# A change to a kernel

A Trainium2 kernel in raw Bass. Each change is traced through the code before it is run; then its result is given, and at the end why.

## The inputs

The reference program's inputs, by name, type and shape:

~~~text
L0_attn_x: float32 [8, 512, 256]
L0_attn_w_down_q: float32 [128, 256]
L0_attn_w_down_kv: float32 [128, 256]
L0_attn_w_up_q: float32 [1024, 128]
L0_attn_w_up_k: float32 [1024, 128]
L0_attn_w_up_v: float32 [1024, 128]
L0_attn_w_out: float32 [256, 1024]
L0_attn_ln_scale: float32 [256]
L0_attn_ln_bias: float32 [256]
L0_ffn_w1: float32 [1024, 256]
L0_ffn_b1: float32 [1024]
L0_ffn_w2: float32 [256, 1024]
L0_ffn_b2: float32 [256]
L1_attn_Wq: float32 [256, 256]
L1_attn_Wk: float32 [256, 256]
L1_attn_Wv: float32 [256, 256]
L1_attn_Wo: float32 [256, 256]
L1_ffn_Wg: float32 [256, 8]
L1_ffn_bg: float32 [8]
L1_ffn_W1: float32 [8, 256, 1024]
L1_ffn_b1: float32 [8, 1024]
L1_ffn_W2: float32 [8, 1024, 256]
L1_ffn_b2: float32 [8, 256]
~~~

## The kernel

This version passes the check below. Parts that the changes do not touch are left out, as marked.

~~~python
from contextlib import ExitStack
import numpy as np
import concourse.bass as bass
from concourse import mybir
F32 = mybir.dt.float32
F32R = mybir.dt.float32r
ALU = mybir.AluOpType
ACT = mybir.ActivationFunctionType
AX = mybir.AxisListType
P = 128
B, S, D = 8, 512, 256
T = B * S
NT = S // P
KC = D // P
H0, DH = 16, 64
NP = H0 // 2
FF = 1024
MC = FF // P
H1, DE = 16, 16
NE = 8
TT = T // P
# ... lines 22 to 28 stand in the diff
CHUNK = WIDE // CHUNKS
PIECES = 8
PIECE = WIDE // PIECES
EPS = 1e-5
SCALE = 1.0 / 8.0
WORKERS = 4
PE, DVE, ACTE, POOL = range(WORKERS)
class Stage:
    def __init__(self, nc, ctx, name):
        self.nc, self.ctx, self.name = nc, ctx, name
        self.cleared = []
        self.arrived = self.lasting("arrived")
        self.go = [self.lasting(f"go{i}") for i in range(WORKERS)]
    def sb(self, name, shape, dt=F32):
        return self.ctx.enter_context(self.nc.sbuf_tensor(f"{self.name}_{name}", shape, dt))
    def bank(self, name, shape=(P, 512)):
        return self.ctx.enter_context(self.nc.psum_tensor(f"{self.name}_{name}", list(shape), F32))
    def lasting(self, name):
        return self.ctx.enter_context(self.nc.semaphore(f"{self.name}_{name}"))
    def sem(self, name):
        s = self.lasting(name)
        self.cleared.append(s)
        return s
    def meet(self, eng, worker):
        eng.sem_inc(self.arrived, 1)
        eng.wait_ge(self.go[worker], 1)
        eng.sem_clear(self.go[worker])
    def lead(self, eng, workers=WORKERS):
        eng.wait_ge(self.arrived, workers)
        for s in self.cleared:
            eng.sem_clear(s)
        eng.sem_clear(self.arrived)
        for go in self.go[:workers]:
            eng.sem_inc(go, 1)
# ... lines 63 to 67 left out
    sem, n = done
# ... lines 69 to 88 left out
def tokens(ap, b):
    return ap[bass.ds(b * S, S), :].rearrange("(t p) d -> p t d", p=P)
def latent(ap, b):
    return ap[bass.ds(b * P, P), :].rearrange("p (i s) -> p i s", i=4)
def stage_f(nc, x, w1_rows, w1_t, w2_t, b1, b2, wd_t, ln_sb, ident_d, part, latents):
    with ExitStack() as ctx:
        st = Stage(nc, ctx, "f")
        sb, bank = st.sb, st.bank
        spent = []
        def sem(name):
            spent.append(st.lasting(name))
            return spent[-1]
        ident = sb("ident", [P, P])
        ones = sb("ones", [P, P])
        b1_c = sb("b1_c", [P, MC])
# ... lines 104 to 114 left out
        x_t = [sb(f"x_t{i}", [P, NT, D]) for i in range(2)]
# ... lines 116 to 137 left out
        with ExitStack() as early:
            def raw(name, shape):
                return early.enter_context(nc.sbuf_tensor(f"f_{name}", shape, F32))
            w2s, w2abs = raw("w2s", [P, MC, D]), raw("w2abs", [P, MC, D])
            w1r, w1s = raw("w1r", [P, MC, D]), raw("w1s", [P, KC, FF])
# ... lines 143 to 149 left out
        x_in = [sem(f"x_in{i}") for i in range(2)]
        w1s_in = [sem(f"w1s_in{i}") for i in range(2)]
        w1r_in = [sem(f"w1r_in{i}") for i in range(2)]
        b1_in = sem("b1_in")
# ... lines 154 to 203 left out
        with nc.Block() as block:
            @block.sync
            def _(sp):
                half = FF // 2
                rows = w1_rows.rearrange("(m p) d -> p m d", p=P)
                turned = w1_t.rearrange("(c p) f -> p c f", p=P)
                sp.dma_start(x_t[0][:], tokens(x, 0)).then_inc(x_in[0], 16)
                sp.dma_start(ident[:], ident_d).then_inc(ident_in, 16)
                sp.dma_start(w1s[:, :, 0:half], turned[:, :, 0:half]).then_inc(w1s_in[0], 16)
                sp.dma_start(w1r[:, 0:MC // 2, :], rows[:, 0:MC // 2, :]).then_inc(w1r_in[0], 16)
                sp.dma_start(b1_c[:], b1).then_inc(b1_in, 16)
# ... lines 215 to 217 left out
                sp.dma_start(w1r[:, MC // 2:, :], rows[:, MC // 2:, :]).then_inc(w1r_in[1], 16)
                sp.dma_start(x_t[1][:], tokens(x, 1)).then_inc(x_in[1], 16)
# ... lines 220 to 222 left out
                def load(b):
                    sp.wait_ge(sum_done, b - 1)
                    sp.dma_start(x_t[b % 2][:], tokens(x, b)).then_inc(x_in[b % 2], 16)
# ... lines 226 to 249 left out
            def _(pool):
                def spread_base(b):
# ... lines 252 to 256 left out
                    for t in range(NT):
                        nc.gpsimd.tensor_scalar(diag[:, t, :], ident[:], rstd2[:, 1, t:t + 1], None,
# ... lines 259 to 262 left out
                    nc.gpsimd.tensor_tensor(base[b % RB][:], x_t[b % 2][:], xn[b % 2][:],
# ... lines 264 to 298 left out
            def _(act):
# ... lines 300 to 302 left out
                def x_high(b):
                    for c in range(KC):
                        act.wait_ge(xT_done, KC * b + c + 1)
                        nc.scalar.copy(xT_hi[b % 2][:, c, :], pT[c][:]).then_inc(xT_hi_done, 1)
# ... lines 307 to 321 left out
                x_high(0)
                act.wait_ge(b1_in, 16)
                for b in range(B):
                    for m in range(MC):
# ... lines 326 to 334 left out
                        for dst in (g[:, k % RG, :], g_hi[b % 2][:, m, :]):
                            nc.scalar.activation(dst, pU[k % 3][:], ACT.Gelu, bias=b1_c[:, m:m + 1],
# ... lines 337 to 347 left out
                        if b + 1 < B:
                            if m == 0:
                                roots(b + 1)
                            if m == 4:
                                x_high(b + 1)
# ... lines 353 to 360 left out
            def _(dve):
                def moments(b):
                    dve.wait_ge(x_in[b % 2], 16 * (b // 2 + 1))
                    for t in range(NT):
                        nc.vector.bn_stats(stats[:, t, :], x_t[b % 2][:, t, :]).then_inc(norm, 1)
# ... lines 366 to 376 left out
                def normalise(b):
# ... lines 378 to 387 left out
                    for t in range(NT):
                        nc.vector.tensor_scalar(xn[b % 2][:, t, :], x_t[b % 2][:, t, :], rstd2[:, 0, t:t + 1],
# ... lines 390 to 466 left out
            def _(pe):
                def transposes(b):
                    pe.wait_ge(norm, normed(b, XN))
                    if b:
                        pe.wait_ge(cols_done, b)
                    for c in range(KC):
                        for t in range(NT):
                            last = nc.tensor.transpose(pT[c][:, t * P:(t + 1) * P],
                                                       xn[b % 2][:, t, c * P:(c + 1) * P], ident[:])
                        last.then_inc(xT_done, 1)
# ... lines 477 to 561 left out
def stage_a(nc, spent, wq_t, wk_t, wv_t, wo_t, rope_c, rope_s, neg_blocks_d, ident_d, one_row_d, part, latents, inverses, x1):
    with ExitStack() as ctx:
        st = Stage(nc, ctx, "a")
        sb, sem = st.sb, st.lasting
        ident = sb("ident", [P, P])
# ... lines 567 to 573 left out
        w_hi = {n: sb(f"w{n}_hi", [P, f], F32R) for n, (_, f) in names.items()}
        w_lo = {n: sb(f"w{n}_lo", [P, f], F32R) for n, (_, f) in names.items()}
# ... lines 576 to 578 left out
        raw_in = {n: sem(f"raw_{n}_in") for n in names}
# ... lines 580 to 588 left out
        w_lo_done = sem("w_lo_done")
# ... lines 590 to 612 left out
        raw = {n: sb(f"raw_{n}", [P, f]) for n, (_, f) in names.items()}
        x_t = sb("x_t", [P, NT, D])
# ... lines 615 to 667 left out
        def wait_filled(eng, *what):
            n = rounds[what]
            eng.wait_ge(round_done[n % 2], n // 2 + 1)
            return pG[n % 2], round_read[n % 2]
        def wait_read(eng, *what):
            n = rounds[what]
            eng.wait_ge(round_read[n % 2], n // 2 + 1)
        with nc.Block() as block:
            @block.sync
            def _(sp):
# ... lines 678 to 681 left out
                def part_for(b):
                    if b >= 1:
                        sp.wait_ge(stored, 16 * b)
                    sp.dma_start(x_t[:], tokens(part, b)).then_inc(part_in, 16)
                def store(b):
# ... lines 687 to 690 left out
                    sp.dma_start(tokens(x1, b), x_t[:]).then_inc(stored, 16)
# ... lines 692 to 708 left out
                def raw_for(n):
                    sp.dma_start(raw[n][:], names[n][0]).then_inc(raw_in[n], 16)
# ... lines 711 to 716 left out
                for dst, src in ((ident, ident_d), (neg_blocks, neg_blocks_d)):
# ... lines 718 to 741 left out
            def _(pe):
# ... lines 743 to 765 left out
                def scores(u, t):
                    pair, done = begin("max", u, t)
                    pe.wait_ge(qk_hi_done, u + 1)
                    for h in range(2):
                        rows = slice(64 * h, 64 * h + 64)
                        last = nc.tensor.matmul(pair[:, h, :], qk_hi[rows, u % RQ, 0, t * P:(t + 1) * P],
                                                qk_hi[rows, u % RQ, 1, :], start=True, stop=True)
                    last.then_inc(done, 1)
                def transpose_maxima(u):
                    pair, done = begin("neg", u)
                    wait_read(pe, "max", u, NT - 1)
                    nc.tensor.transpose(pair[:, 0, 0:P], row_max[:, u % 2, :, :].rearrange("p h d -> p (h d)"),
                                        ident[:]).then_inc(done, 1)
                def shifted(u, t):
# ... lines 780 to 786 left out
                    for i, (k, q) in enumerate(((lo, hi), (hi, lo), (hi, hi))):
                        for h in range(2):
                            rows = slice(64 * h, 64 * h + 64)
                            nc.tensor.matmul(pT[:, h, :], k[rows, 1, ks], q[rows, 0, :], start=(i == 0), stop=False)
                    if t == 0:
                        wait_read(pe, "neg", u)
                    for h in range(2):
                        rows = slice(64 * h, 64 * h + 64)
                        last = nc.tensor.matmul(pT[:, h, :], ones[rows, :], neg_max[rows, u % 2, :, :],
# ... lines 796 to 846 left out
                pe.wait_ge(w_lo_done, 2)
                for u in (0, 1):
                    queries_and_keys(u)
                pe.wait_ge(w_lo_done, 3)
# ... lines 851 to 884 left out
            def _(dve):
# ... lines 886 to 916 left out
                def add_out(b, t):
                    pair, read = wait_filled(dve, "out", b, t)
                    dve.wait_ge(part_in, 16 * (b + 1))
                    nc.vector.tensor_tensor(x_t[:, t, :], pair[:, 0, 0:D], x_t[:, t, :], ALU.add).then_inc(read, 1)
                for s in spent:
                    dve.sem_clear(s)
                for i, n in enumerate(names):
                    dve.wait_ge(w_split, i + 1)
                    nc.vector.tensor_tensor(w_lo[n][:], raw[n][:], w_hi[n][:], ALU.subtract).then_inc(w_lo_done, 1)
# ... lines 926 to 958 left out
                for t in range(NT):
                    dve.wait_ge(last_out, t + 1)
                    nc.vector.tensor_tensor(x_t[:, t, :], last_bank[t], x_t[:, t, :], ALU.add).then_inc(last_added, 1)
            @block.scalar
            def _(act):
# ... lines 964 to 968 left out
                def values(b, half, i):
# ... lines 970 to 977 left out
                    act.sem_inc(read, 1)
# ... lines 979 to 983 left out
                for n in names:
                    act.wait_ge(raw_in[n], 16)
                    nc.scalar.copy(w_hi[n][:], raw[n][:]).then_inc(w_split, 1)
# ... lines 987 to 1005 left out
            def _(pool):
# ... lines 1007 to 1049 left out
def stage_b(nc, wq_t, wk_t, wvg_t, wo_t, bg, own2_d, causal_d, blocks_d, before_d, ident_d,
            lower_d, ids_d, starts_d, thresholds_d, weights, x1, out, dens, invs, rows, dispatch):
    with ExitStack() as ctx:
        st = Stage(nc, ctx, "b")
        sb, sem = st.sb, st.lasting
        ident = dispatch.ident
        own2 = sb("own2", [P, 2])
        causal = sb("causal", [P, P])
        blocks = sb("blocks", [P, 8, CL])
        before = sb("before", [P, NE, NE])
        bg_row = sb("bg_row", [P, NE])
        wo = sb("wo", [P, 4, D])
# ... lines 1062 to 1068 stand in the diff
        xm = sb("xm", [P, RM, NT, DW])
        stats = sb("stats", [P, NT, 6])
        mean_var = sb("mean_var", [P, NT, 2])
        small = sb("small", [P, 4, NT])
        xT_hi = sb("xT_hi", [P, KC, S], F32R)
        xT_lo = sb("xT_lo", [P, KC, S], F32R)
        ex = sb("ex", [P, NC1, S])
        qT = sb("qT", [P, 2, NC1, S])
        kT = sb("kT", [P, 2, NC1, S])
        q_own = dispatch.own
        k_nat = sb("k_nat", [P, 2, NT - 1, D])
        v = sb("v", [P, 2, NT, H1, CL])
        a = dispatch.scores
# ... lines 1082 to 1103 left out
        pad = sb("pad", [P, TB, DW])
        thresholds = sb("thresholds", [P, NE, MAX_TRIPS - 1])
        above = sb("above", [P, NE, MAX_TRIPS - 1])
        n_trips = sb("n_trips", [P, NE])
        counts = sb("counts", [P, NE], mybir.dt.int32)
        trips, rest, late = dispatch.trips, dispatch.rest, dispatch.late
# ... lines 1110 to 1118 left out
        w_lo_done = sem("w_lo_done")
# ... lines 1120 to 1122 left out
        x_in = [sem(f"x_in{i}") for i in range(RX)]
# ... lines 1124 to 1138 left out
        den_in = sem("den_in")
        inv_step = sem("inv_step")
        inv_out = sem("inv_out")
        inv_in = sem("inv_in")
        norm_done = sem("norm_done")
        gate_step = sem("gate_step")
        gate_exp = sem("gate_exp")
        prior_step = sem("prior_step")
        slot_step = sem("slot_step")
# ... lines 1148 to 1153 stand in the diff
        stored = [sem(f"stored{i}") for i in range(RX)]
        GATE, SLOT = 12, 9
        rounds = {}
        def number(*what):
            rounds[what] = len(rounds)
        def number_slot(b, t):
            for c in range(NC1):
                if t < 3:
                    number("xqk"[t], b, c)
# ... lines 1163 to 1178 left out
        def wait_filled(eng, *what):
            n = rounds[what]
            eng.wait_ge(round_done[n % 2], n // 2 + 1)
            return pG[n % 2], round_read[n % 2]
        def wait_read(eng, *what):
            n = rounds[what]
            eng.wait_ge(round_read[n % 2], n // 2 + 1)
        with nc.Block() as block:
            @block.sync
            def _(sp):
                def load(b):
                    if b >= RX:
                        sp.wait_ge(stored[b % RX], 16 * (b // RX))
                    sp.dma_start(x_t[:, b % RX, :, :], tokens(x1, b)).then_inc(x_in[b % RX], 16)
                def invert(b):
                    sp.wait_ge(o_out, NT * (b + 1))
                    sp.dma_start(dens[b % 2, :, :], o[16:P:32, b % 2, :, :].rearrange("j g q -> j (g q)")).then_inc(den_out, 16)
                    sp.wait_ge(den_out, 16 * (b + 1))
                    sp.dma_start(den[:], dens[b % 2, :, :].rearrange("j (r e) -> (j r) e", e=64)).then_inc(den_in, 16)
                    sp.wait_ge(inv_step, 2 * b + 2)
                    sp.dma_start(invs[b % 2, :, :].rearrange("j (r e) -> (j r) e", e=64), den[:]).then_inc(inv_out, 16)
                    sp.wait_ge(inv_out, 16 * (b + 1))
                    if b >= 1:
                        sp.wait_ge(norm_done, NT * b)
# ... lines 1203 to 1208 stand in the diff
                load(0)
                sp.dma_start(ident[:], ident_d).then_inc(ident_in, 16)
                for i, (n, (src, _)) in enumerate(names.items()):
                    sp.dma_start(raw[n][:], src).then_inc(raw_in[i], 16)
                later = ((own2, own2_d), (causal, causal_d), (blocks, blocks_d), (before, before_d), (bg_row, bg), (wo, wo_t),
                         (lower, lower_d), (ids, ids_d), (starts, starts_d), (thresholds, thresholds_d))
                for dst, src in later:
                    sp.dma_start(dst[:], src).then_inc(loaded, 16)
                load(1)
                sp.dma_start(dispatch.raw[:], weights[0:P, :]).then_inc(dispatched, 16)
                for b in range(B + 1):
                    if b + 2 < B:
                        load(b + 2)
                    if b >= 1:
# ... lines 1223 to 1232 stand in the diff
            def _(pe):
                def begin(*what):
                    n = rounds[what]
                    if n >= 2:
                        pe.wait_ge(round_read[n % 2], n // 2)
                    return pG[n % 2], round_done[n % 2]
                def transpose_x(b, c):
                    bank, done = begin("x", b, c)
                    pe.wait_ge(ln_step, LN_ALL * (b + 1))
                    for t in range(NT):
                        last = nc.tensor.transpose(bank[:, t * P:(t + 1) * P], xm[:, b % RM, t, c * P:(c + 1) * P], ident[:])
# ... lines 1244 to 1260 left out
                def transpose_k(b, c):
                    bank, done = begin("k_nat", b, c)
                    wait_read(pe, "k", b, c)
                    for t in range(NT - 1):
                        last = nc.tensor.transpose(bank[:, t * P:(t + 1) * P], kT[:, b % 2, c, t * P:(t + 1) * P], ident[:])
                    last.then_inc(done, 1)
                def scores(b, t):
                    n = NT * b + t
                    ts = slice(t * P, (t + 1) * P)
                    for c in range(NC1):
# ... lines 1271 to 1275 left out
                        for i in range(4):
                            rows = slice(32 * i, 32 * i + 32)
                            last = nc.tensor.matmul(pA[:, i, 2 * P * c:2 * P * (c + 1)].rearrange("p (o q) -> p o q", o=2),
                                                    kT[rows, b % 2, c, ts], q_own[rows, b % 2, c, :, ts],
# ... lines 1280 to 1345 left out
                for t in range(NT):
                    if t >= 1:
                        pe.wait_ge(w_lo_done, t)
# ... lines 1349 to 1368 left out
            def _(dve):
                def norm_variance(b):
                    dve.wait_ge(x_in[b % RX], 16 * (b // RX + 1))
                    for t in range(NT):
                        nc.vector.bn_stats(stats[:, t, :], x_t[:, b % RX, t, :]).then_inc(ln_step, 1)
# ... lines 1374 to 1378 left out
                def norm(b):
                    if b >= RM:
                        dve.wait_ge(sent[b % RM], 32 * NT * (b // RM))
                        wait_read(dve, "x", b - RM, NC1 - 1)
# ... lines 1383 to 1389 left out
                    for t in range(NT):
                        nc.vector.tensor_scalar(xm[:, b % RM, t, 0:D], x_t[:, b % RX, t, :], rstd[:, t:t + 1],
# ... lines 1392 to 1434 left out
                def add_out(b, t):
                    bank, read = wait_filled(dve, "out", b, t)
                    nc.vector.tensor_tensor(x_t[:, b % RX, t, :], bank[:, 0:D], x_t[:, b % RX, t, :],
# ... lines 1438 to 1471 left out
                def count_tiles():
                    wait_read(dve, "rank", B - 1)
                    nc.vector.tensor_copy(counts[:], ranks[:, NT, :]).then_inc(counted, 1)
                    nc.vector.tensor_tensor(above[:], ranks[:, NT, :].unsqueeze(2).to_broadcast([P, NE, MAX_TRIPS - 1]),
                                            thresholds[:], ALU.is_gt).then_inc(counted, 1)
# ... lines 1477 to 1479 left out
                    nc.vector.tensor_scalar(trips[:], n_trips[:], 1.0, None, ALU.add).then_inc(counted, 1)
                    nc.vector.tensor_scalar(rest[:], n_trips[:], 1.0, float(CHUNKS - 1), ALU.add, ALU.min).then_inc(counted, 1)
                    nc.vector.tensor_scalar(late[:], n_trips[:], float(PIECES // 2), float(PIECES // 2 - 1), ALU.mult,
# ... lines 1483 to 1494 left out
                for i, n in enumerate(names):
                    dve.wait_ge(w_split, i + 1)
                    nc.vector.tensor_tensor(w_lo[n][:], raw[n][:], w_hi[n][:], ALU.subtract).then_inc(w_lo_done, 1)
# ... lines 1498 to 1529 left out
            def _(act):
# ... lines 1531 to 1533 left out
                def x_high(b, c):
                    bank, _ = wait_filled(act, "x", b, c)
                    if b >= 1:
                        wait_filled(act, "v", b - 1, NT - 1)
                    nc.scalar.copy(xT_hi[:, c, :], bank[:]).then_inc(xT_hi_done, 1)
                def exponential(w, b, c):
                    bank, _ = wait_filled(act, w, b, c)
# ... lines 1541 to 1575 left out
                def make(b, t):
                    for c in range(NC1):
                        if t == 0:
                            x_high(b, c)
                        elif t < 3:
                            exponential("xqk"[t], b, c)
                    if t == 3:
                        for i in range(NT):
                            values(b, i)
                        for c in range(NC1):
                            keys(b, c)
                        gate_exponential(b)
                def end_experts():
                    act.wait_ge(counted, 6)
# ... lines 1590 to 1597 stand in the diff
                    nc.scalar.copy(w_hi[n][:], raw[n][:]).then_inc(w_split, 1)
                act.wait_ge(fills, 2)
                for t in range(NT):
                    make(0, t)
                norm_root(1)
                for b in range(B):
                    for t in range(NT):
                        if t == 2:
                            take_ranks(b)
# ... lines 1607 to 1613 left out
                for i in range(CHUNKS):
                    part_ = slice(i * CHUNK, (i + 1) * CHUNK)
                    nc.scalar.copy(dispatch.w_hi[:, part_], dispatch.raw[:, part_]).then_inc(first_hi, 1)
                end_experts()
            @block.gpsimd
            def _(pool):
                for dst, value in ((v, 1.0), (inv_rows, 0.0), (ones, 1.0), (pad, 0.0)):
                    nc.gpsimd.memset(dst[:], value).then_inc(fills, 1)
                nc.gpsimd.memset(xm[:, :, :, D:DW], 0.0).then_inc(fills, 1)
# ... lines 1623 to 1650 left out
                def find_slots(b):
                    wait_read(pool, "rank", b)
                    if b >= 2:
                        pool.wait_ge(sent[(b - 2) % RM], 32 * NT * ((b - 2) // RM + 1))
# ... lines 1655 to 1664 left out
                    nc.gpsimd.tensor_copy(xm[:, b % RM, :, D:D + 1], ids[:, NT * b:NT * b + NT].unsqueeze(2)).then_inc(slot_step, 1)
                    pool.wait_ge(slot_step, SLOT * b + SLOT)
                def send(b, t):
                    for i in range(2):
                        pool.indirect_dma_start(out=rows,
                                                out_offset=bass.IndirectOffsetOnAxis(ap=slots[:, b % 2, i, t:t + 1], axis=0),
                                                in_=xm[:, b % RM, t, :], in_offset=None).then_inc(sent[b % RM], 16)
                nc.gpsimd.tensor_scalar(pad[:, :, D:D + 1], ids[:, 0:TB].unsqueeze(2), float(T), None, ALU.add).then_inc(fills, 1)
# ... lines 1673 to 1690 left out
                for i in range(CHUNKS):
                    part_ = slice(i * CHUNK, (i + 1) * CHUNK)
                    pool.wait_ge(first_hi, i + 1)
                    nc.gpsimd.tensor_tensor(dispatch.w_lo[:, part_], dispatch.raw[:, part_], dispatch.w_hi[:, part_],
                                            ALU.subtract).then_inc(first_lo, 1)
                pool.wait_ge(first_lo, CHUNKS)
                for i in range(RM):
                    pool.wait_ge(sent[i], 32 * NT * ((B - 1 - i) // RM + 1))
def stage_c(nc, weights, b1, b2, rows, out, dispatch):
    with ExitStack() as ctx:
        st = Stage(nc, ctx, "c")
        sb, sem = st.sb, st.lasting
        ident, trips, rest, late = dispatch.ident, dispatch.trips, dispatch.rest, dispatch.late
        RW = 3
        w_hi = [dispatch.w_hi] + [sb(f"w_hi{i}", [P, WIDE], F32R) for i in range(1, RW)]
        w_lo = [dispatch.w_lo] + [sb(f"w_lo{i}", [P, WIDE], F32R) for i in range(1, RW)]
        raw = [dispatch.raw] + [sb(f"raw{i}", [P, WIDE]) for i in range(1, RW)]
        b1_c = sb("b1_c", [P, NE, MC])
        b2_row = sb("b2_row", [P, NE, D])
        RH, LAG = 4, 3
        x_t = sb("x_t", [P, TB, DW])
        xT_hi = sb("xT_hi", [P, KC, TILE], F32R)
        xT_lo = sb("xT_lo", [P, KC, TILE], F32R)
        h = sb("h", [P, RH, TILE])
        h_hi = sb("h_hi", [P, RH, TILE], F32R)
        h_lo = sb("h_lo", [P, RH, TILE], F32R)
        y = sb("y", [P, TB, D])
        ids_f = sb("ids_f", [P, TB])
        ids = sb("ids", [P, TB], mybir.dt.int32)
        pX = [st.bank(f"pX{c}", (P, TILE)) for c in range(KC)]
        pU = [st.bank(f"pU{i}", (P, TILE)) for i in range(RH)]
        pY = [st.bank(f"pY{t}", (P, D)) for t in range(TB)]
        b1_in = sem("b1_in")
        b2_in = sem("b2_in")
        raw_in = [sem(f"raw_in{i}") for i in range(RW)]
# ... lines 1726 to 1734 stand in the diff
        xT_hi_done = sem("xT_hi_done")
        xT_lo_done = sem("xT_lo_done")
        up_done = [sem(f"up_done{i}") for i in range(RH)]
        relu_done = [sem(f"relu_done{i}") for i in range(RH)]
        h_lo_done = [sem(f"h_lo_done{i}") for i in range(RH)]
        down_done = sem("down_done")
        y_done = sem("y_done")
        y_free = sem("y_free")
        y_sent = sem("y_sent")
# ... lines 1744 to 1750 stand in the diff
            eng.dma_start(raw[e % RW][:], weights[e * P:(e + 1) * P, :]).then_inc(raw_in[e % RW], 16)
        def seen(eng, s, n):
            eng.wait_ge(s, n)
            eng.sem_clear(s)
        def wait_split(eng, e):
# ... lines 1756 to 1762 stand in the diff
            return e >= 1 and e + 2 < NE
        def piece(e, i, k):
            return e % RW, bass.ds((i % 2) * (WIDE // 2) + k * PIECE, PIECE)
        with nc.Block() as block:
            @block.sync
            def _(sp):
# ... lines 1769 to 1790 stand in the diff
                        last = product(nc, pU[m % RH][:], w_hi[w][:, c * FF + m * P:c * FF + (m + 1) * P],
                                       w_lo[w][:, c * FF + m * P:c * FF + (m + 1) * P], xT_hi[:, c, :],
                                       xT_lo[:, c, :], c == 0, c == KC - 1)
                    last.then_inc(up_done[m % RH], 1)
                def down(w, m):
                    seen(pe, h_lo_done[m % RH], 1)
                    cols = slice(KC * FF + m * D, KC * FF + (m + 1) * D)
                    for t in range(TB):
                        ts = slice(t * P, (t + 1) * P)
                        last = product(nc, pY[t][:], h_hi[:, m % RH, ts], h_lo[:, m % RH, ts], w_hi[w][:, cols],
# ... lines 1801 to 1807 stand in the diff
                    with pe.Fori(0, tiles_of(pe, e)):
                        seen(pe, xT_lo_done, KC)
                        for m in range(MC):
                            up(w, m)
# ... lines 1812 to 1835 stand in the diff
                        wait_raw(act, e + 2)
                    with act.Fori(0, tiles_of(act, e)) as i:
                        for m in range(MC):
                            seen(act, up_done[m % RH], 1)
                            for dst in (h, h_hi):
                                nc.scalar.activation(dst[:, m % RH, :], pU[m % RH][:], ACT.Relu,
                                                     bias=b1_c[:, e, m:m + 1]).then_inc(relu_done[m % RH], 1)
                            if by_engines(e) and not m % 2:
                                cast(e + 2, i, m // 2)
                        x_high()
            @block.vector
            def _(dve):
                def x_low():
                    for c in range(KC):
                        dve.wait_ge(xT_hi_done, c + 1)
                        if c == KC - 1:
                            dve.sem_clear(xT_hi_done)
                        nc.vector.tensor_tensor(xT_lo[:, c, :], pX[c][:], xT_hi[:, c, :],
                                                ALU.subtract).then_inc(xT_lo_done, 1)
                def split_low(e, i, k):
                    w, at = piece(e, i, k)
# ... lines 1857 to 1862 stand in the diff
                            seen(dve, relu_done[m % RH], 2)
                            nc.vector.tensor_tensor(h_lo[:, m % RH, :], h[:, m % RH, :], h_hi[:, m % RH, :],
                                                    ALU.subtract).then_inc(h_lo_done[m % RH], 1)
                            if by_engines(e) and m % 2 and m < MC - 1:
                                split_low(e + 2, i, m // 2)
                        x_low()
                        if by_engines(e):
                            split_low(e + 2, i, PIECES // 2 - 1)
                            seen(dve, low_done, PIECES // 2)
                        dve.wait_ge(b2_in, 16)
                        seen(dve, y_free, 1)
                        for t in range(TB):
                            dve.wait_ge(down_done, t + 1)
                            if t == TB - 1:
                                dve.sem_clear(down_done)
                            nc.vector.tensor_tensor(y[:, t, :], pY[t][:], b2_row[:, e, :], ALU.add).then_inc(y_done, 1)
                    if by_engines(e):
                        dve.sem_inc(tile_splits, 1)
            @block.gpsimd
            def _(pool):
                def split_high(e, at, wide=CHUNK):
                    w, part = e % RW, bass.ds(at, wide)
                    nc.gpsimd.tensor_copy(w_hi[w][:, part], raw[w][:, part]).then_inc(w_step, 1)
                def split_low(e, at, wide=CHUNK):
                    w, part = e % RW, bass.ds(at, wide)
                    seen(pool, w_step, 1)
                    nc.gpsimd.tensor_tensor(w_lo[w][:, part], raw[w][:, part], w_hi[w][:, part],
                                            ALU.subtract).then_inc(w_step, 1)
                    seen(pool, w_step, 1)
                def load_ids(at):
                    pool.dma_start(ids_f[:], rows[bass.ds(at, TILE), D:D + 1].rearrange("(t p) o -> p (t o)", p=P),
                                   allow_slow_non_contiguous=True).then_inc(ids_in, 16)
                def send():
# ... lines 1896 to 1898 left out
                    seen(pool, ids_done, 1)
                    for t in range(TB):
                        if t == TB - 1:
                            seen(pool, y_done, TB)
                        pool.indirect_dma_start(out=out, out_offset=bass.IndirectOffsetOnAxis(ap=ids[:, t:t + 1], axis=0),
                                                in_=y[:, t, :], in_offset=None, compute_op=ALU.add).then_inc(y_sent, 16)
                def settle():
                    pool.wait_ge(y_sent, 16 * TB)
                    for s in (ids_in, y_sent):
# ... lines 1908 to 1914 stand in the diff
                    split_low(1, k * CHUNK)
# ... lines 1916 to 1941 stand in the diff
    c, s = np.cos(freqs), np.sin(freqs)
    return (np.ascontiguousarray(np.concatenate([c, c, c, c])).astype(np.float32),
            np.ascontiguousarray(np.concatenate([s, -s, s, -s])).astype(np.float32))
def neg_blocks():
    m = np.zeros((P, NT, P), np.float32)
    for h in range(2):
        for t in range(NT):
            m[DH * h + t, t, :] = -1.0
    return m
def one_rows():
    m = np.zeros((P, GROUP, P), np.float32)
# ... lines 1953 to 1958 stand in the diff
    for g in range(4):
        for j in range(4):
            h = 8 * (g // 2) + 2 * j + g % 2
            w[j, :DE, g, :] = m[DE * h:DE * h + DE]
    return w.reshape(P, 4, m.shape[1])
def lay_out(a):
    even, odd = np.arange(0, DH, 2), np.arange(1, DH, 2)
    rows = (DH * np.arange(H0)[:, None] + np.concatenate([even, odd])[None]).ravel()
    by_chunk = lambda m: m.reshape(-1, P, m.shape[-1]).transpose(1, 0, 2).reshape(P, -1)
    down = np.stack([a["L0_attn_w_down_q"], a["L0_attn_w_down_kv"]])
    cos, sin = rope_tables()
    return {
        "x": a["L0_attn_x"].reshape(T, D),
        "w1_rows": a["L0_ffn_w1"],
        "w1_t": a["L0_ffn_w1"].T,
        "w2_t": a["L0_ffn_w2"].T,
        "b1": a["L0_ffn_b1"].reshape(MC, P).T,
        "b2": np.broadcast_to(a["L0_ffn_b2"], (P, D)),
        "ident_d": np.eye(P, dtype=np.float32),
        "wd_t": down.reshape(2, P, KC, P).transpose(3, 2, 0, 1).reshape(P, -1),
        "wq_t": a["L0_attn_w_up_q"][rows].T,
        "wk_t": a["L0_attn_w_up_k"][rows].T,
        "wv_t": a["L0_attn_w_up_v"].T,
        "wo_t": by_chunk(a["L0_attn_w_out"].T),
        "ln_sb": np.stack([a["L0_attn_ln_scale"].reshape(KC, P), a["L0_attn_ln_bias"].reshape(KC, P)]).transpose(2, 0, 1),
# ... lines 1984 to 1987 left out
        "l1_wq": by_chunk(a["L1_attn_Wq"].T),
        "l1_wk": by_chunk(a["L1_attn_Wk"].T),
        "l1_wvg": by_chunk(np.concatenate([a["L1_attn_Wv"].T, a["L1_ffn_Wg"]], 1)),
        "l1_wo": by_group(a["L1_attn_Wo"].T),
        "bg": np.broadcast_to(a["L1_ffn_bg"], (P, NE)),
        "own2_d": np.repeat(np.tile(np.eye(2, dtype=np.float32), (4, 1)), DE, axis=0),
        "causal_d": np.triu(np.ones((P, P), np.float32)),
        "blocks_d": np.repeat(np.repeat(np.eye(8, dtype=np.float32), DE, axis=0)[:, :, None], CL, axis=2),
        "weights": np.concatenate([
            a["L1_ffn_W1"].reshape(NE, KC, P, FF).transpose(0, 2, 1, 3).reshape(NE, P, -1),
            a["L1_ffn_W2"].reshape(NE, MC, P, D).transpose(0, 2, 1, 3).reshape(NE, P, -1)], 2).reshape(NE * P, WIDE),
        "e_b1": a["L1_ffn_b1"].reshape(NE, MC, P).transpose(2, 0, 1),
# ... lines 2000 to 2006 stand in the diff
class Dispatch:
    def __init__(self, nc, ctx):
        def sb(name, shape, dt=F32):
            return ctx.enter_context(nc.sbuf_tensor(f"d_{name}", shape, dt))
        self.ident = sb("ident", [P, P])
        self.trips = sb("trips", [P, NE], mybir.dt.int32)
        self.rest = sb("rest", [P, NE], mybir.dt.int32)
        self.late = sb("late", [P, NE], mybir.dt.int32)
        self.raw = sb("raw", [P, WIDE])
        with ExitStack() as early:
            self.scores = early.enter_context(nc.sbuf_tensor("d_scores", [P, 2, 4, NC1, 2, P], F32))
# ... lines 2018 to 2023 stand in the diff
    def of(names):
        return [aps[n] for n in names.split()]
    spent = stage_f(nc, *of("x w1_rows w1_t w2_t b1 b2 wd_t ln_sb ident_d part latents"))
    stage_a(nc, spent, *of("wq_t wk_t wv_t wo_t rope_c rope_s neg_blocks ident_d one_row part latents inverses x1"))
    with ExitStack() as ctx:
        dispatch = Dispatch(nc, ctx)
        stage_b(nc, *of("l1_wq l1_wk l1_wvg l1_wo bg own2_d causal_d blocks_d before_d ident_d lower_d ids starts "
                        "thresholds weights x1 out dens invs rows"), dispatch)
        stage_c(nc, *of("weights e_b1 e_b2 rows out"), dispatch)
def kernel(**inputs):
    import concourse.bacc as bacc
    from concourse.bass_utils import run_bass_kernel_spmd
    arrays = {n: np.ascontiguousarray(v) for n, v in lay_out({k: np.asarray(v) for k, v in inputs.items()}).items()}
    nc = bacc.Bacc("TRN2", target_bir_lowering=False, num_devices=1)
    aps = {n: nc.dram_tensor(f"in_{n}", a.shape, F32, kind="ExternalInput").ap() for n, a in arrays.items()}
    for n, shape in SCRATCH.items():
        aps[n] = nc.dram_tensor(f"mid_{n}", shape, F32, kind="Internal").ap()
    aps["out"] = nc.dram_tensor("out_x", (T + TILE, D), F32, kind="ExternalOutput").ap()
    program(nc, aps)
    result = run_bass_kernel_spmd(nc, [{f"in_{n}": a for n, a in arrays.items()}], core_ids=[0])
    return result.results[0]["out_x"][:T].reshape(B, S, D)
~~~

## The check

Each version is built for the chip and then run in the instruction-level simulator with its race detector on. The run must end, and the outputs must be finite and agree with the reference within bounds. A version can fail by a data race, a semaphore race, a deadlock, NaN or inf, wrong values, a read of memory that it has not written, or a refusal by the build. The simulator fills memory that was never written with NaN and refuses most reads of bytes that still belong to an earlier tile.

## Change 1, to the kernel above

~~~diff
--- before.py
+++ after.py
@@ -22,7 +22,7 @@
 TILE = 256
 TB = TILE // P
 MAX_TRIPS = T // TILE
-CAP = T + TILE
+CAP = T + 2 * TILE
 DW = D + 16
 WIDE = 2 * KC * FF
 CHUNKS = 4
@@ -1062,7 +1062,7 @@
         names = {"q": (wq_t, KC * D), "k": (wk_t, KC * D), "v": (wvg_t, KC * VG)}
         w_hi = {n: sb(f"w{n}_hi", [P, f], F32R) for n, (_, f) in names.items()}
         w_lo = {n: sb(f"w{n}_lo", [P, f], F32R) for n, (_, f) in names.items()}
-        raw = {n: sb(f"raw_{n}", [P, f]) for n, (_, f) in names.items()}
+        raw = {"q": dispatch.raw_q, "k": dispatch.raw_k, "v": sb("raw_v", [P, names["v"][1]])}
         RX = 4
         x_t = sb("x_t", [P, RX, NT, D])
         RM = 3
@@ -1148,6 +1148,7 @@
         sent = [sem(f"sent{i}") for i in range(RM)]
         counted = sem("counted")
         padded = sem("padded")
+        rows_in = sem("rows_in")
         dispatched = sem("dispatched")
         first_hi = sem("first_hi")
         first_lo = sem("first_lo")
@@ -1203,6 +1204,12 @@
                     for j in range(4):
                         sp.dma_start(inv_rows[32 * j:32 * j + 16, :, :].rearrange("p g q -> p (g q)"),
                                      invs[b % 2, j:j + 1, :].to_broadcast([16, 4 * S])).then_inc(inv_in, 16)
+                def first_rows():
+                    sp.wait_ge(w_lo_done, len(names))
+                    sp.wait_ge(padded, 16 * (NE + 2))
+                    for i in range(RM):
+                        sp.wait_ge(sent[i], 32 * NT * ((B - 1 - i) // RM + 1))
+                    sp.dma_start(dispatch.rows, rows[0:TILE, :].rearrange("(t p) d -> p t d", p=P)).then_inc(rows_in, 16)
                 def store(b):
                     wait_read(sp, "out", b, NT - 1)
                     sp.dma_start(tokens(out, b), x_t[:, b % RX, :, :]).then_inc(stored[b % RX], 16)
@@ -1223,10 +1230,11 @@
                         invert(b - 1)
                         if b == B:
                             store(b - 2)
+                            first_rows()
                         if b != B - 1:
                             store(b - 1)
                 sp.wait_ge(dispatched, 16)
-                sp.wait_ge(padded, 16 * (NE + 1))
+                sp.wait_ge(rows_in, 16)
                 for i in range(RX):
                     sp.wait_ge(stored[i], 16 * B // RX)
             @block.tensor
@@ -1590,8 +1598,9 @@
                     act.dma_start(out[T:T + TILE, :].rearrange("(t p) d -> p t d", p=P), pad[:, :, 0:D]).then_inc(padded, 16)
                     for e in range(NE):
                         count = act.value_load(counts[0:1, e:e + 1], min_val=0, max_val=T)
-                        act.dma_start(rows[bass.ds(count + e * CAP, TILE), :].rearrange("(t p) d -> p t d", p=P),
-                                     pad[:]).then_inc(padded, 16)
+                        for at in range(e * CAP, e * CAP + (TILE if e else 2 * TILE), TILE):
+                            act.dma_start(rows[bass.ds(count + at, TILE), :].rearrange("(t p) d -> p t d", p=P),
+                                          pad[:]).then_inc(padded, 16)
                 norm_root(0)
                 for i, n in enumerate(names):
                     act.wait_ge(raw_in[i], 16)
@@ -1726,9 +1735,9 @@
         w_step = sem("w_step")
         cast_done = [sem(f"cast_done{i}") for i in range(PIECES // 2)]
         tile_splits = sem("tile_splits")
+        late_done = sem("late_done")
         low_done = sem("low_done")
         pool_splits = sem("pool_splits")
-        splits = sem("splits")
         x_in = sem("x_in")
         x_free = sem("x_free")
         xT_done = sem("xT_done")
@@ -1744,7 +1753,7 @@
         ids_in = sem("ids_in")
         ids_done = sem("ids_done")
         def tiles_of(eng, e):
-            return eng.value_load(trips[0:1, e:e + 1], min_val=1, max_val=MAX_TRIPS)
+            return eng.value_load(trips[0:1, e:e + 1], min_val=1 if e else 2, max_val=MAX_TRIPS)
         def row_of(e, i):
             return nc.s_assert_le(i, MAX_TRIPS - 1) * TILE + e * CAP
         def load_weights(eng, e):
@@ -1756,7 +1765,8 @@
             if e in (1, 2):
                 eng.wait_ge(pool_splits, e)
             elif e > 2:
-                eng.wait_ge(splits, e - 2)
+                eng.wait_ge(tile_splits, e - 2)
+                eng.wait_ge(late_done, e - 2)
         def wait_raw(eng, e):
             eng.wait_ge(raw_in[e % RW], 16 * (e // RW + (e % RW > 0)))
         def by_engines(e):
@@ -1769,22 +1779,20 @@
                 def load(at):
                     seen(sp, x_free, 1)
                     sp.dma_start(x_t[:], rows[bass.ds(at, TILE), :].rearrange("(t p) d -> p t d", p=P)).then_inc(x_in, 16)
-                sp.dma_start(b1_c[:], b1).then_inc(b1_in, 16)
                 sp.sem_inc(x_free, 1)
                 for e in range(NE):
-                    if e + 3 < NE:
+                    if e >= 1 and e + 3 < NE:
                         wait_split(sp, e)
                         load_weights(sp, e + 3)
-                    with sp.Fori(0, tiles_of(sp, e)) as i:
+                    with sp.Fori(0 if e else 1, tiles_of(sp, e)) as i:
                         load(row_of(e, i))
                 load(0)
             @block.tensor
             def _(pe):
-                def transposes():
-                    seen(pe, x_in, 16)
+                def transposes(x):
                     for c in range(KC):
                         for t in range(TB):
-                            last = nc.tensor.transpose(pX[c][:, t * P:(t + 1) * P], x_t[:, t, c * P:(c + 1) * P], ident[:])
+                            last = nc.tensor.transpose(pX[c][:, t * P:(t + 1) * P], x[:, t, c * P:(c + 1) * P], ident[:])
                         last.then_inc(xT_done, 1)
                 def up(w, m):
                     for c in range(KC):
@@ -1801,7 +1809,7 @@
                                        w_lo[w][:, cols], m == 0, m == MC - 1)
                         if m == MC - 1:
                             last.then_inc(down_done, 1)
-                transposes()
+                transposes(dispatch.rows)
                 for e in range(NE):
                     w = e % RW
                     wait_split(pe, e)
@@ -1812,24 +1820,30 @@
                             if m >= LAG:
                                 down(w, m - LAG)
                             if m == MC - 3:
-                                transposes()
+                                seen(pe, x_in, 16)
+                                transposes(x_t)
                         for m in range(MC - LAG, MC):
                             down(w, m)
             @block.scalar
             def _(act):
-                def x_high():
+                def x_high(release=True):
                     for c in range(KC):
                         act.wait_ge(xT_done, c + 1)
                         nc.scalar.copy(xT_hi[:, c, :], pX[c][:]).then_inc(xT_hi_done, 1)
                     act.sem_clear(xT_done)
-                    act.sem_inc(x_free, 1)
+                    if release:
+                        act.sem_inc(x_free, 1)
                 def cast(e, i, k):
                     w, at = piece(e, i, k)
+                    if k == PIECES // 2 - 1:
+                        act.wait_ge(late_done, e - 2)
                     nc.scalar.copy(w_hi[w][:, at], raw[w][:, at]).then_inc(cast_done[k], 1)
-                x_high()
+                act.dma_start(b1_c[:], b1).then_inc(b1_in, 16)
+                x_high(False)
                 load_weights(nc.scalar, 1)
                 act.dma_start(b2_row[:], b2).then_inc(b2_in, 16)
                 load_weights(nc.scalar, 2)
+                load_weights(nc.scalar, 3)
                 act.wait_ge(b1_in, 16)
                 for e in range(NE):
                     if by_engines(e):
@@ -1857,6 +1871,7 @@
                     seen(dve, cast_done[k], 1)
                     nc.vector.tensor_tensor(w_lo[w][:, at], raw[w][:, at], w_hi[w][:, at], ALU.subtract).then_inc(low_done, 1)
                 x_low()
+                dve.sem_inc(y_free, 1)
                 for e in range(NE):
                     with dve.Fori(0, tiles_of(dve, e)) as i:
                         for m in range(MC):
@@ -1908,7 +1923,6 @@
                         pool.dma_reset(range(s.num, s.num + 1))
                         pool.sem_clear(s)
                     pool.sem_inc(y_free, 1)
-                pool.sem_inc(y_sent, 16 * TB)
                 pool.wait_ge(raw_in[1], 16)
                 for k in range(CHUNKS):
                     split_high(1, k * CHUNK)
@@ -1916,26 +1930,25 @@
                 pool.sem_inc(pool_splits, 1)
                 pool.wait_ge(raw_in[2], 16)
                 for e in range(NE):
+                    if by_engines(e):
+                        wait_raw(pool, e + 2)
+                        with pool.Fori(pool.value_load(late[0:1, e:e + 1], min_val=0, max_val=PIECES // 2 - 1), PIECES // 2) as i:
+                            split_high(e + 2, i * PIECE + WIDE // 2, PIECE)
+                            split_low(e + 2, i * PIECE + WIDE // 2, PIECE)
+                        pool.sem_inc(late_done, 1)
                     with pool.Fori(0, tiles_of(pool, e)) as i:
-                        settle()
                         load_ids(row_of(e, i))
                         if e == 0:
                             split_high(2, (i % CHUNKS) * CHUNK)
                         send()
                         if e == 0:
                             split_low(2, (i % CHUNKS) * CHUNK)
+                        settle()
                     if e == 0:
                         with pool.Fori(pool.value_load(rest[0:1, 0:1], min_val=1, max_val=CHUNKS - 1), CHUNKS) as i:
                             split_high(2, i * CHUNK)
                             split_low(2, i * CHUNK)
                         pool.sem_inc(pool_splits, 1)
-                    if by_engines(e):
-                        pool.wait_ge(tile_splits, e)
-                        with pool.Fori(pool.value_load(late[0:1, e:e + 1], min_val=0, max_val=PIECES // 2 - 1), PIECES // 2) as i:
-                            split_high(e + 2, i * PIECE + WIDE // 2, PIECE)
-                            split_low(e + 2, i * PIECE + WIDE // 2, PIECE)
-                        pool.sem_inc(splits, 1)
-                settle()
 def rope_tables():
     inv_freq = 1.0 / 10000.0 ** (np.arange(0, DH, 2, dtype=np.float32) / DH)
     freqs = np.outer(np.arange(S, dtype=np.float32), inv_freq)[:, (2 * np.arange(32)) % 32].T
@@ -1953,6 +1966,10 @@
     for g in range(GROUP):
         for h in range(2):
             m[DH * h + g, g, DH * h:DH * h + DH] = 1.0
+    return m
+def tile_ends():
+    m = np.tile(TILE * np.arange(1, MAX_TRIPS, dtype=np.float32), (P, NE, 1))
+    m[:, 0, 0] = -1.0
     return m
 def by_group(m):
     w = np.zeros((4, CL, 4, m.shape[1]), np.float32)
@@ -2000,7 +2017,7 @@
         "e_b2": np.broadcast_to(a["L1_ffn_b2"], (P, NE, D)),
         "ids": np.arange(T, dtype=np.float32).reshape(TT, P).T,
         "starts": np.broadcast_to(CAP * np.arange(NE, dtype=np.float32), (P, NT, NE)),
-        "thresholds": np.broadcast_to(TILE * np.arange(1, MAX_TRIPS, dtype=np.float32), (P, NE, MAX_TRIPS - 1)),
+        "thresholds": tile_ends(),
         "lower_d": np.triu(np.ones((P, P), np.float32), 1),
         "before_d": np.broadcast_to(np.tril(np.ones((NE, NE)), -1).astype(np.float32), (P, NE, NE)),
     }
@@ -2018,6 +2035,10 @@
             self.own = early.enter_context(nc.sbuf_tensor("d_own", [P, 2, NC1, 2, S], F32))
         self.w_hi = sb("w_hi", [P, WIDE], F32R)
         self.w_lo = sb("w_lo", [P, WIDE], F32R)
+        with ExitStack() as early:
+            self.raw_q = early.enter_context(nc.sbuf_tensor("d_raw_q", [P, KC * D], F32))
+            self.raw_k = early.enter_context(nc.sbuf_tensor("d_raw_k", [P, KC * D], F32))
+        self.rows = sb("rows", [P, 2 * KC * D])[:, 0:TB * DW].rearrange("p (t d) -> p t d", d=DW)
 SCRATCH = {"part": (T, D), "x1": (T + S, D), "latents": ((B + 1) * P, 4 * S), "inverses": (2, 2, GROUP, S),
            "dens": (2, 4, 4 * S), "invs": (2, 4, 4 * S), "rows": (NE * CAP, DW)}
 def program(nc, aps):
~~~

### Trace

1. The hunks in order.
 - `CAP` becomes T+512 = 4608.
 - Stage b's `raw` for q and k moves to `dispatch.raw_q`/`raw_k`.
 - New semaphore `rows_in`, and a new `first_rows` on sp, called at b == B. The end wait on `padded` becomes one on `rows_in`.
 - `end_experts` pads expert 0 with two tiles.
 - Stage c: `late_done` replaces `splits`, `tiles_of` takes a minimum of 2 for expert 0, and `wait_split` waits on two semaphores.
 - sp no longer loads `b1_c` or weights 3, and its expert 0 loop starts at 1.
 - `transposes` takes its source. The first `x_high` frees nothing, `cast` waits on `late_done`, and act issues b1 and weights 3.
 - DVE seeds `y_free`. Pool's late splits move before the tiles of e, and `settle` moves to the tile's end.
 - `tile_ends` changes the thresholds. `Dispatch` gains `rows` over the freed `raw_q` and `raw_k`.

2. Space and operands. `raw_q` and `raw_k` are 2048 bytes each, as before, and `rows` is 2·2·256·4 = 4096 bytes over the same range, so stage b does not grow apart from a move. Stage c gains 4 KiB: nine WIDE arrays are 144 KiB, b2 8, x_t 2.1, xT 4, h 12, y 2, small ones about 1, new 4, giving about 177 KiB against about 208. The view needs 2·272 = 544 of 1024 columns. It is SBUF, legal as a DMA target and as a transpose input.

3. Does the DMA into `dispatch.rows` overwrite q's and k's raw weights while they are read? The view covers all 512 columns of `raw_q` and the first 32 of `raw_k`. Readers are act's `w_hi` copy and DVE's subtract. DVE waits `w_split` i+1 and increments `w_lo_done` once per name; sp waits `w_lo_done` 3. Both readers and the original loads are finished. Closed by `sp.wait_ge(w_lo_done, len(names))`.

4. Are rows 0..255 of DRAM complete when `first_rows` reads? Increments of `padded`: one for `out`, two for expert 0, seven for the others, so 10·16 = 160. The wait is 16·(8+2) = 160. Scatters: `sent[i]` is waited at its final value for i = 0, 1, 2, the counts pool itself uses at its end. The Trainium skill's page on DMA says only the full count means that all data landed, and each wait is for the full total. With count 0, pads fill rows 0..511; with count 100, the scatter fills 0..99 and pads 100..611. Every byte read is written.

5. Can `first_rows` deadlock before `store(B-1)`? It needs `end_experts`, hence `counted` 6 and the ranks of B-1, and pool's sends of B-1. The printed waits of `find_slots` name rank reads, `sent` and pool's own `slot_step`, and those of `load` name `stored` for b ≥ 4, all loads being issued by then. Nothing printed that `first_rows` needs waits on the final store. Inverses for B-1 were issued by `invert(b - 1)` before it. No cycle in the printed code.

6. Bounds with the new CAP. Expert 0, count 4096: the second pad ends at 4096+512 = 4608 = CAP, just short of expert 1. Expert 7: 4096+7·4608+256 is below 8·4608. `starts` and the scratch shape both use CAP, and 36864 is exact in fp32.

7. Trips of expert 0. Thresholds are -1, 512, 768 and so on. Count 0: 1 above, trips 2. Count 300: 1, trips 2. Count 600: 2, trips 3. Count 4096: -1 and 512..3840 make 15, trips 16. The minimum of 2 holds, and rows 0..511 exist by step 4. Does the second padding tile repeat a scatter index in one DMA? Pad ids are 4096..4351, in order and repeating with period 256. With count 100, tile 1 holds 156..255 and then 0..155, so both of its 128-row DMAs have unique and mutually disjoint indices. Adding to these rows touches only the cut-off part of `out`.

8. x hand-over. Let N be the sum of trips. sp loads (N-1)+1 = N times; PE takes `x_in` N times, the first transposes needing none. `x_free` gets 1 from sp and N from act, N are consumed, and 1 is left. First trip: sp loads row 256, PE at m = 5 sees `x_in` and clears it before the transposes, act copies and frees, and only then does sp load again. The first transposes read `dispatch.rows`, whose landing sp awaited through `rows_in` before stage b's block ended. `trips[0]` ≥ 2 keeps `Fori(1, ...)` non-empty.

9. y hand-over. DVE seeds `y_free` with 1 and consumes it in tile 0. Pool increments it only in `settle`, after `y_sent` 32, which follows the last send's `seen(pool, y_done, TB)`, after DVE's clear. So no wait can be met by either of two increments. `y_sent` starts at 0 now that the 32 seed is gone, and each tile adds 32. The last tile's settle replaces the removed final one, so the last scatter is awaited. `ids_in` is reset after its own DMA is consumed; lines 1896 to 1898 of `send` are left out and unchanged.

10. Late splits moved forward: does pool write `w_hi[(e+2)%3]` while PE reads it for expert e-1? For e = 1 the slot is 0, expert 0's. Pool has just run `settle` of the last tile of e-1, which needs `y_done`, hence `down_done` of PE's last product. PE matmuls complete in program order by the Trainium skill's TensorE page. The slot is free. Raw: `wait_raw(pool, 3)` is `raw_in[0]` ≥ 16, act's load; e = 2 needs `raw_in[1]` 32, e = 5 needs 48 (weights 1, 4, 7).

11. Pool against act and DVE in that slot. Trips 1: `late` = 0, pool takes second-half pieces 0..3, act only i = 0, the first half; disjoint. Trips ≥ 2: `late` = 3, pool takes piece 3 of the second half. Act reaches it at i = 1, k = 3 and waits `late_done` ≥ e, which pool increments after `seen(w_step)`. DVE follows through `cast_done[3]`. Pieces 0..2 never meet.

12. Do consumers see all pieces? `wait_split(3)` waits `tile_splits` 1 and `late_done` 1. DVE increments the first after `seen(dve, low_done, 4)` in every tile, having taken act's casts. sp reloads `raw[e % 3]` after the same two waits: e = 1, 2 by `pool_splits`, e = 3 with 1 and 1, e = 4 with 2 and 2 (weights 7). Weights 3 go to `raw[0]`, whose stage b readers end with `pool.wait_ge(first_lo, CHUNKS)`.

13. Cycle check for `late_done`: act in tile 0 of e, m = 6 waits for pool, pool waits for DVE's y of e-1 and raw e+2. DVE's y of e-1 needs act's work of e-1 only, already issued. For e ≥ 2 raw e+2 is issued by sp in its iteration e-1, behind splits of e-1; for e = 1 act issues it before its tiles. No cycle. For expert 0, `rest` is 2 or 3, so chunks 0 to 3 of expert 2 are all split.

14. Semaphore numbers: stage b holds one more, stage c the same number. How `nc.semaphore` hands out the numbers between stages is not shown, so no fault can be shown. The riskiest new accesses are `first_rows` into the old raw weights, closed by the `w_lo_done`, `padded` and `sent` waits, and pool's early write of the freed weight slot, closed by the last `send`'s `seen(pool, y_done, TB)`. The forecast is a run that ends with correct values.

Verdict before the run: it passes the check (chance of passing: 84 in 100).

### Result

The version passed the check. It also gave the right result on a Trainium2 chip.

## Why change 1 passed

A near version failed with a semaphore race:

~~~text
SemaphoreRace: PE (I-17716) waits for semaphore $135 c_x_in >= 16 but is not ordered after Pool (I-20104) (cleared it to 0), which can make it false again after SP (I-17428) (incremented it to 16) met it: on hardware the wait may pass before that, after it, or never.
~~~

From that version to this one:

~~~diff
--- before.py
+++ after.py
@@ -23,5 +23,5 @@
 TB = TILE // P
 MAX_TRIPS = T // TILE
-CAP = T + TILE
+CAP = T + 2 * TILE
 DW = D + 16
 WIDE = 2 * KC * FF
@@ -1207,5 +1207,5 @@
                 def first_rows():
                     sp.wait_ge(w_lo_done, len(names))
-                    sp.wait_ge(padded, 16 * (NE + 1))
+                    sp.wait_ge(padded, 16 * (NE + 2))
                     for i in range(RM):
                         sp.wait_ge(sent[i], 32 * NT * ((B - 1 - i) // RM + 1))
@@ -1599,6 +1599,7 @@
                     for e in range(NE):
                         count = act.value_load(counts[0:1, e:e + 1], min_val=0, max_val=T)
-                        act.dma_start(rows[bass.ds(count + e * CAP, TILE), :].rearrange("(t p) d -> p t d", p=P),
-                                     pad[:]).then_inc(padded, 16)
+                        for at in range(e * CAP, e * CAP + (TILE if e else 2 * TILE), TILE):
+                            act.dma_start(rows[bass.ds(count + at, TILE), :].rearrange("(t p) d -> p t d", p=P),
+                                          pad[:]).then_inc(padded, 16)
                 norm_root(0)
                 for i, n in enumerate(names):
@@ -1753,5 +1754,5 @@
         ids_done = sem("ids_done")
         def tiles_of(eng, e):
-            return eng.value_load(trips[0:1, e:e + 1], min_val=1, max_val=MAX_TRIPS)
+            return eng.value_load(trips[0:1, e:e + 1], min_val=1 if e else 2, max_val=MAX_TRIPS)
         def row_of(e, i):
             return nc.s_assert_le(i, MAX_TRIPS - 1) * TILE + e * CAP
@@ -1784,5 +1785,5 @@
                         wait_split(sp, e)
                         load_weights(sp, e + 3)
-                    with sp.Fori(0, tiles_of(sp, e)) as i:
+                    with sp.Fori(0 if e else 1, tiles_of(sp, e)) as i:
                         load(row_of(e, i))
                 load(0)
@@ -1923,6 +1924,4 @@
                         pool.sem_clear(s)
                     pool.sem_inc(y_free, 1)
-                seen(pool, x_in, 16)
-                pool.sem_inc(x_free, 1)
                 pool.wait_ge(raw_in[1], 16)
                 for k in range(CHUNKS):
@@ -1968,4 +1967,8 @@
         for h in range(2):
             m[DH * h + g, g, DH * h:DH * h + DH] = 1.0
+    return m
+def tile_ends():
+    m = np.tile(TILE * np.arange(1, MAX_TRIPS, dtype=np.float32), (P, NE, 1))
+    m[:, 0, 0] = -1.0
     return m
 def by_group(m):
@@ -2015,5 +2018,5 @@
         "ids": np.arange(T, dtype=np.float32).reshape(TT, P).T,
         "starts": np.broadcast_to(CAP * np.arange(NE, dtype=np.float32), (P, NT, NE)),
-        "thresholds": np.broadcast_to(TILE * np.arange(1, MAX_TRIPS, dtype=np.float32), (P, NE, MAX_TRIPS - 1)),
+        "thresholds": tile_ends(),
         "lower_d": np.triu(np.ones((P, P), np.float32), 1),
         "before_d": np.broadcast_to(np.tril(np.ones((NE, NE)), -1).astype(np.float32), (P, NE, NE)),
~~~

The likeliest break was the hand-over of x. The first tile now comes from `dispatch.rows`, so PE's first `transposes` takes no `x_in`, and the loads into `x_t` must match N takes for N tiles. `with sp.Fori(0 if e else 1, tiles_of(sp, e)) as i:` drops the one surplus load and `load(0)` ends the chain. Each `x_in` is then met and cleared by PE alone, and `x_free` comes back only from act after its copies.

The near version kept `Fori(0, ...)`, so row 0 was loaded once more. Pool swallowed that load with `seen(pool, x_in, 16)` and `pool.sem_inc(x_free, 1)`. PE's `seen(pe, x_in, 16)` in its first tile waits on the same semaphore, and nothing put it after Pool's clear. The message names these: PE waits for `c_x_in >= 16`, Pool cleared it, SP's increment met it. The rule, a wait that is not ordered after a clear of its semaphore which can make it false again, comes from the message.

Starting at 1 needs at least two trips for expert 0 if the loop is not to be empty. `m[:, 0, 0] = -1.0` gives them, the second pad fills rows up to count+512, and `CAP = T + 2 * TILE` holds it.

The trace in hindsight. The forecast was right. Step 8 decided it: N loads, N takes by PE, and no other taker of `x_in`; step 7 supplied the two trips it needs. Step 14's "Semaphore numbers: stage b holds one more, stage c the same number" holds: stage b adds `rows_in`, and stage c adds `late_done` and drops `splits`. Step 10's "e = 5 needs 48 (weights 1, 4, 7)" recounts to 16·(2+1) = 48. Step 5 leaned on left-out lines of stage b and step 9 on those of `send`. The result settles the doubts of both for the tested inputs, along with step 14's about numbering between stages.

To carry over. When a first loop item is taken from another buffer, count the loads, takes and frees of the old hand-over semaphore, and check that one engine alone waits on it and clears it. If the loop then starts at 1, check that the trip count and the padded rows guarantee a second item.
